# Squares moved from PSUM to SBUF and weighed half a block at a time, with a five-slot gather ring and a double-buffered sum bank

A Trainium2 kernel in raw Bass, reviewed for correctness before it was run.

## The reference

~~~python
import numpy as np
import jax
import jax.numpy as jnp
def _softmax(x, axis=-1):
    return jax.nn.softmax(x, axis=axis)
def _gelu(x):
    return jax.nn.gelu(x, approximate=True)
def _silu(x):
    return jax.nn.silu(x)
def _sigmoid(x):
    return jax.nn.sigmoid(x)
def _layernorm(x, axis=-1, eps=1e-05):
    m = jnp.mean(x, axis=axis, keepdims=True)
    v = jnp.var(x, axis=axis, keepdims=True)
    return (x - m) / jnp.sqrt(v + eps)
def _scatter_add(tgt, idx, src, axis=0):
    return tgt.at[idx].add(src)
def _segment_sum(src, seg, n):
    return jax.ops.segment_sum(src, seg, n)
kernel_name = 'mk_rec_standalone_d1_rec_r8_ffe0c0'
def setup_inputs(seed: int=0):
    np.random.seed(seed)
    _w = jnp.asarray
    def _rec_inputs():
        import jax
        import jax.numpy as jnp
        _rk = jax.random.key(seed)
        r_xv = -9.80646e-05 + 1.00041 * jax.random.normal(jax.random.fold_in(_rk, 1), (2048, 32), jnp.float32)
        r_xi = jnp.stack([jax.random.randint(jax.random.fold_in(jax.random.fold_in(_rk, 2), 0), (2048,), 0, 1250, jnp.int32), jax.random.randint(jax.random.fold_in(jax.random.fold_in(_rk, 2), 1), (2048,), 0, 1250, jnp.int32), jax.random.randint(jax.random.fold_in(jax.random.fold_in(_rk, 2), 2), (2048,), 0, 1250, jnp.int32), jax.random.randint(jax.random.fold_in(jax.random.fold_in(_rk, 2), 3), (2048,), 3, 1250, jnp.int32), jax.random.randint(jax.random.fold_in(jax.random.fold_in(_rk, 2), 4), (2048,), 0, 1250, jnp.int32), jax.random.randint(jax.random.fold_in(jax.random.fold_in(_rk, 2), 5), (2048,), 0, 1250, jnp.int32), jax.random.randint(jax.random.fold_in(jax.random.fold_in(_rk, 2), 6), (2048,), 0, 1250, jnp.int32), jax.random.randint(jax.random.fold_in(jax.random.fold_in(_rk, 2), 7), (2048,), 0, 1250, jnp.int32), jax.random.randint(jax.random.fold_in(jax.random.fold_in(_rk, 2), 8), (2048,), 0, 1250, jnp.int32), jax.random.randint(jax.random.fold_in(jax.random.fold_in(_rk, 2), 9), (2048,), 0, 1250, jnp.int32), jax.random.randint(jax.random.fold_in(jax.random.fold_in(_rk, 2), 10), (2048,), 1, 1250, jnp.int32), jax.random.randint(jax.random.fold_in(jax.random.fold_in(_rk, 2), 11), (2048,), 1, 1250, jnp.int32), jax.random.randint(jax.random.fold_in(jax.random.fold_in(_rk, 2), 12), (2048,), 0, 9999, jnp.int32), jax.random.randint(jax.random.fold_in(jax.random.fold_in(_rk, 2), 13), (2048,), 0, 1250, jnp.int32), jax.random.randint(jax.random.fold_in(jax.random.fold_in(_rk, 2), 14), (2048,), 0, 1250, jnp.int32), jax.random.randint(jax.random.fold_in(jax.random.fold_in(_rk, 2), 15), (2048,), 2, 1250, jnp.int32), jax.random.randint(jax.random.fold_in(jax.random.fold_in(_rk, 2), 16), (2048,), 0, 1250, jnp.int32), jax.random.randint(jax.random.fold_in(jax.random.fold_in(_rk, 2), 17), (2048,), 0, 1250, jnp.int32), jax.random.randint(jax.random.fold_in(jax.random.fold_in(_rk, 2), 18), (2048,), 0, 1250, jnp.int32), jax.random.randint(jax.random.fold_in(jax.random.fold_in(_rk, 2), 19), (2048,), 0, 1250, jnp.int32), jax.random.randint(jax.random.fold_in(jax.random.fold_in(_rk, 2), 20), (2048,), 0, 1250, jnp.int32), jax.random.randint(jax.random.fold_in(jax.random.fold_in(_rk, 2), 21), (2048,), 0, 1250, jnp.int32), jax.random.randint(jax.random.fold_in(jax.random.fold_in(_rk, 2), 22), (2048,), 0, 1250, jnp.int32), jax.random.randint(jax.random.fold_in(jax.random.fold_in(_rk, 2), 23), (2048,), 0, 1250, jnp.int32), jax.random.randint(jax.random.fold_in(jax.random.fold_in(_rk, 2), 24), (2048,), 0, 1250, jnp.int32), jax.random.randint(jax.random.fold_in(jax.random.fold_in(_rk, 2), 25), (2048,), 1, 1250, jnp.int32), jax.random.randint(jax.random.fold_in(jax.random.fold_in(_rk, 2), 26), (2048,), 1, 1250, jnp.int32), jax.random.randint(jax.random.fold_in(jax.random.fold_in(_rk, 2), 27), (2048,), 2, 9999, jnp.int32), jax.random.randint(jax.random.fold_in(jax.random.fold_in(_rk, 2), 28), (2048,), 0, 1250, jnp.int32), jax.random.randint(jax.random.fold_in(jax.random.fold_in(_rk, 2), 29), (2048,), 0, 1250, jnp.int32), jax.random.randint(jax.random.fold_in(jax.random.fold_in(_rk, 2), 30), (2048,), 1, 1250, jnp.int32), jax.random.randint(jax.random.fold_in(jax.random.fold_in(_rk, 2), 31), (2048,), 0, 1250, jnp.int32)], axis=1)
        return (r_xv, r_xi)
    r_xv, r_xi = _rec_inputs()
    def _L0_rec_setup():
        import jax, jax.numpy as jnp
        import numpy as np
        F = 32
        V = 1250
        D = 496
        H = 1024
        OUT = 1
        B = 2048
        key = jax.random.key(seed)
        ks = jax.random.split(key, 8)
        xv = jax.random.normal(ks[0], (B, F), dtype=jnp.float32)
        xi = jax.random.randint(ks[1], (B, F), 0, V, dtype=jnp.int64)
        emb = jax.random.normal(ks[2], (F, V, D), dtype=jnp.float32) * 0.05
        W1 = jax.random.normal(ks[3], (F, H), dtype=jnp.float32) * (1.0 / np.sqrt(F))
        b1 = jax.random.normal(ks[4], (H,), dtype=jnp.float32) * 0.01
        W2 = jax.random.normal(ks[5], (H + D, OUT), dtype=jnp.float32) * (1.0 / np.sqrt(H + D))
        b2 = jax.random.normal(ks[6], (OUT,), dtype=jnp.float32) * 0.01
        return {'xv': xv, 'xi': xi, 'emb': emb, 'W1': W1, 'b1': b1, 'W2': W2, 'b2': b2}
    _L0_rec_all = _L0_rec_setup()
    _L0_rec_in = {k: v for k, v in _L0_rec_all.items() if k in ('emb', 'W1', 'b1', 'W2', 'b2')}
    del _L0_rec_all
    return {'r_xv': r_xv, 'r_xi': r_xi, 'L0_rec_emb': _L0_rec_in['emb'], 'L0_rec_W1': _L0_rec_in['W1'], 'L0_rec_b1': _L0_rec_in['b1'], 'L0_rec_W2': _L0_rec_in['W2'], 'L0_rec_b2': _L0_rec_in['b2']}
def reference(r_xv, r_xi, L0_rec_emb, L0_rec_W1, L0_rec_b1, L0_rec_W2, L0_rec_b2):
    import jax
    import jax.numpy as jnp
    def _L0_rec_ref(xv, xi, emb, W1, b1, W2, b2):
        import jax, jax.numpy as jnp
        import numpy as np
        F = 32
        V = 1250
        D = 496
        H = 1024
        OUT = 1
        B = 2048
        gathered = jax.vmap(lambda table, idx: table[idx], in_axes=(0, 1), out_axes=1)(emb, xi)
        e = gathered * xv[:, :, None]
        s = jnp.sum(e, axis=1)
        qi = 0.5 * (s * s - jnp.sum(e * e, axis=1))
        h = jax.nn.relu(xv @ W1 + b1)
        x = jnp.concatenate([qi, h], axis=1)
        return x @ W2 + b2
    y = _L0_rec_ref(r_xv, r_xi, L0_rec_emb, L0_rec_W1, L0_rec_b1, L0_rec_W2, L0_rec_b2)
    return y
_drawn_inputs = setup_inputs
def setup_inputs(seed=0):
    import zlib
    import numpy as np
    out = dict(_drawn_inputs(seed))
    spreads = {}
    factors = {'L0_rec_b1': 6.749}
    for name, (base, spread) in spreads.items():
        noise = np.random.default_rng([zlib.crc32(name.encode()), seed]).standard_normal(out[name].shape)
        drawn = base * np.exp(spread * noise) if base else spread * noise
        out[name] = jnp.asarray(drawn.astype(out[name].dtype))
    for name, factor in factors.items():
        out[name] = (out[name] * factor).astype(out[name].dtype)
    return out
~~~

## The kernel before

This version passed the check below.

~~~python
from contextlib import ExitStack
import concourse.bass as bass
from concourse import mybir
ALU = mybir.AluOpType
ACT = mybir.ActivationFunctionType
F32 = mybir.dt.float32
I32 = mybir.dt.int32
P = 128
GROUPS = 4
COLS = P // GROUPS
def fm_kernel(nc, index, value, value_t, emb, w1, b1, w2, b2, out):
    fields, batch = value_t.shape
    rows, dim = emb.shape
    vocab = rows // fields
    hidden = w1.shape[1]
    per = P // COLS
    blocks = batch // P
    quads = fields // per
    gathers = index.shape[1]
    in_block = quads * GROUPS
    halves = hidden // 512
    pairs = 2
    pair_arrived = 16 * GROUPS // pairs
    freed = 2
    in_summed = quads // freed
    lines = blocks * GROUPS
    assert per * quads == fields and gathers == blocks * in_block and dim <= 512
    assert lines <= P and halves == 2
    with ExitStack() as ctx:
        def sb(name, shape, dt=F32):
            return ctx.enter_context(nc.sbuf_tensor(name, shape, dt))
        def psum(name, shape):
            return ctx.enter_context(nc.psum_tensor(name, shape, F32))
        def sem(name):
            return ctx.enter_context(nc.semaphore(name))
        index_raw = sb("index_raw", [P, gathers], I32)
        index_wrap = sb("index_wrap", [P, gathers])
        index_rows = sb("index_rows", [P, gathers], I32)
        values = sb("values", [P, 2, gathers])
        first_row = sb("first_row", [P, in_block])
        column_less_row = sb("column_less_row", [P, COLS])
        own_sample = sb("own_sample", [P, COLS])
        own_group = sb("own_group", [P, GROUPS])
        weights = sb("weights", [P, 2, in_block, COLS])
        gathered = sb("gathered", [P, quads, GROUPS, dim])
        weighted = sb("weighted", [P, GROUPS + 1, dim])
        weighted_hidden = sb("weighted_hidden", [P, halves, 512])
        w2_all = sb("w2_all", [P, dim + hidden])
        b2_all = sb("b2_all", [P, 1])
        w1_b1 = sb("w1_b1", [fields + 1, hidden])
        value_rows = sb("value_rows", [fields + 1, batch])
        sum_squared = sb("sum_squared", [P, dim])
        norms = sb("norms", [P, blocks, quads, GROUPS])
        norm_lines = sb("norm_lines", [P, blocks, GROUPS])
        hidden_part = sb("hidden_part", [P, blocks])
        sum_part = sb("sum_part", [P, blocks])
        hidden_lines = sb("hidden_lines", [P, blocks, GROUPS])
        sum_lines = sb("sum_lines", [P, blocks, GROUPS])
        y = sb("y", [lines, COLS])
        squares = psum("squares", [P, GROUPS, 512])
        sum_ps = psum("sum_ps", [P, 512])
        hidden_ps = psum("hidden_ps", [P, halves, 512])
        y_ps = psum("y_ps", [P, 512])
        first_loaded = sem("first_loaded")
        index_loaded = sem("index_loaded")
        values_loaded = sem("values_loaded")
        w1_loaded = sem("w1_loaded")
        w2_loaded = sem("w2_loaded")
        rows_known = sem("rows_known")
        setup = sem("setup")
        index_ready = sem("index_ready")
        weights_ready = sem("weights_ready")
        fetched = [[sem(f"fetched{s}_{half}") for half in range(pairs)] for s in range(quads)]
        squared = sem("squared")
        normed = sem("normed")
        summed = sem("summed")
        sum_squared_ready = sem("sum_squared_ready")
        sum_squared_used = sem("sum_squared_used")
        ones_ready = sem("ones_ready")
        hidden_ready = sem("hidden_ready")
        hidden_used = sem("hidden_used")
        hidden_lines_ready = sem("hidden_lines_ready")
        norm_lines_ready = sem("norm_lines_ready")
        sum_lines_ready = sem("sum_lines_ready")
        y_summed = sem("y_summed")
        y_ready = sem("y_ready")
        stored = sem("stored")
        block = ctx.enter_context(nc.Block())
        @block.sync
        def _(sp):
            sp.dma_start(index_raw[:, 0:in_block], index[:, 0:in_block]).then_inc(first_loaded, 16)
            sp.dma_start(values[:, 0], value).then_inc(values_loaded, 16)
            sp.dma_start(index_raw[:, in_block:gathers], index[:, in_block:]
                         ).then_inc(index_loaded, 16)
            sp.dma_start(w2_all[:], w2.rearrange("n o -> o n").to_broadcast([P, dim + hidden])
                         ).then_inc(w2_loaded, 16)
            sp.dma_start(b2_all[:], b2.to_broadcast([P, 1])).then_inc(w2_loaded, 16)
            sp.wait_ge(y_ready, 1)
            sp.dma_start(out.rearrange("(l b) o -> l (b o)", b=COLS), y[:]).then_inc(stored, 16)
            sp.wait_ge(stored, 16)
        @block.gpsimd
        def _(pool):
            for f in range(per):
                nc.gpsimd.iota(first_row[f * COLS:(f + 1) * COLS, :], [[per * vocab, quads], [0, GROUPS]],
                               base=f * vocab, channel_multiplier=0,
                               allow_small_or_imprecise_dtypes=True).then_inc(rows_known, 1)
            pool.wait_ge(rows_known, per)
            for f in range(per):
                nc.gpsimd.iota(column_less_row[f * COLS:(f + 1) * COLS, :], [[1, COLS]], base=0,
                               channel_multiplier=-1,
                               allow_small_or_imprecise_dtypes=True).then_inc(rows_known, 1)
            for i in range(blocks):
                if i < 2:
                    pool.wait_ge(index_ready, i + 1)
                for s in range(quads):
                    if i > 0 and s % freed == 0:
                        pool.wait_ge(summed, (i - 1) * in_summed + s // freed + 1)
                    for j in range(GROUPS):
                        g = i * in_block + s * GROUPS + j
                        nc.gpsimd.indirect_dma_start(
                            out=gathered[:, s, j, :], out_offset=None, in_=emb,
                            in_offset=bass.IndirectOffsetOnAxis(ap=index_rows[:, g:g + 1], axis=0),
                        ).then_inc(fetched[s][j // pairs], 16)
        @block.scalar
        def _(act):
            act.dma_start(w1_b1[0:fields, :], w1).then_inc(w1_loaded, 16)
            act.dma_start(w1_b1[fields:fields + 1, :], b1).then_inc(w1_loaded, 16)
            act.dma_start(value_rows[0:fields, :], value_t).then_inc(w1_loaded, 16)
            def square_sums(i):
                act.wait_ge(summed, (i + 1) * in_summed)
                if i > 0:
                    act.wait_ge(sum_squared_used, i)
                nc.scalar.activation(sum_squared[:], sum_ps[:, 0:dim],
                                     ACT.Square).then_inc(sum_squared_ready, 1)
            for i in range(blocks):
                for s in range(quads):
                    if i + s > 0:
                        act.wait_ge(normed, i * quads + s)
                    for half in range(pairs):
                        pair = slice(pairs * half, pairs * half + pairs)
                        act.wait_ge(fetched[s][half], (i + 1) * pair_arrived)
                        nc.scalar.activation(squares[:, pair, 0:dim],
                                             gathered[:, s, pair], ACT.Square).then_inc(squared, 1)
                    if s == 0 and i > 0:
                        square_sums(i - 1)
            square_sums(blocks - 1)
        @block.tensor
        def _(pe):
            pe.wait_ge(w1_loaded, 48)
            for i in range(blocks):
                pe.wait_ge(weights_ready, i + 1)
                for s in range(quads):
                    if i == blocks - 1 and s == quads - 1:
                        for half in range(pairs):
                            pe.wait_ge(fetched[s][half], (i + 1) * pair_arrived)
                    else:
                        pe.wait_ge(squared, (i * quads + s + 1) * pairs)
                    if s == 0 and i > 0:
                        pe.wait_ge(sum_squared_ready, i)
                    for j in range(GROUPS):
                        last = nc.tensor.matmul(sum_ps[j * COLS:(j + 1) * COLS, 0:dim],
                                                weights[:, i % 2, s * GROUPS + j, :],
                                                gathered[:, s, j, :],
                                                start=(s == 0), stop=(s == quads - 1),
                                                tile_position=(0, j * COLS))
                    if s % freed == freed - 1:
                        last.then_inc(summed, 1)
                    if s == 2:
                        if i == 0:
                            pe.wait_ge(ones_ready, 1)
                        else:
                            pe.wait_ge(hidden_used, i)
                        for h in range(halves):
                            last = nc.tensor.matmul(hidden_ps[:, h, :], value_rows[:, i * P:(i + 1) * P],
                                                    w1_b1[:, h * 512:(h + 1) * 512],
                                                    start=True, stop=True)
                        last.then_inc(hidden_ready, 1)
            def add_lines(part, first, last):
                return nc.tensor.matmul(y_ps[0:lines, 0:COLS], part[:].rearrange("p i j -> p (i j)"),
                                        own_sample[:], start=first, stop=last)
            pe.wait_ge(hidden_lines_ready, 1)
            add_lines(hidden_lines, True, False)
            pe.wait_ge(norm_lines_ready, 1)
            add_lines(norm_lines, False, False)
            pe.wait_ge(sum_lines_ready, 1)
            add_lines(sum_lines, False, True).then_inc(y_summed, 1)
        @block.vector
        def _(dve):
            done = [0]
            def step(instruction):
                done[0] += 1
                instruction.then_inc(setup, 1)
                dve.wait_ge(setup, done[0])
            def rows_of(first, last):
                columns = slice(first * in_block, last * in_block)
                by_block = [P, last - first, in_block]
                step(nc.vector.tensor_scalar(index_wrap[:, columns], index_raw[:, columns], 0.0,
                                             float(vocab), ALU.is_lt, ALU.mult))
                step(nc.vector.scalar_tensor_tensor(
                    index_wrap[:, columns], index_raw[:, columns], float(vocab - 1),
                    index_wrap[:, columns], ALU.min, ALU.add))
                nc.vector.scalar_tensor_tensor(
                    index_rows[:, columns].rearrange("p (i g) -> p i g", g=in_block),
                    index_wrap[:, columns].rearrange("p (i g) -> p i g", g=in_block), 0.0,
                    first_row[:].unsqueeze(1).to_broadcast(by_block),
                    ALU.max, ALU.add).then_inc(index_ready, 1)
            def refill_weights(i):
                nc.vector.scalar_tensor_tensor(
                    weights[:, i % 2],
                    y_ps[:, P:P + COLS].unsqueeze(1).to_broadcast([P, in_block, COLS]), 1.0,
                    values[:, 0, i * in_block:(i + 1) * in_block].unsqueeze(2).to_broadcast(
                        [P, in_block, COLS]),
                    ALU.mult, ALU.mult).then_inc(weights_ready, 1)
            def weigh_sums(i):
                dve.wait_ge(sum_squared_ready, i + 1)
                nc.vector.scalar_tensor_tensor(
                    weighted[:, GROUPS], sum_squared[:], 0.5, w2_all[:, 0:dim], ALU.mult, ALU.mult,
                    accum_out=sum_part[:, i:i + 1]).then_inc(sum_squared_used, 1)
            def by_line(part, lines_of, first, last):
                count = [P, last - first, GROUPS]
                return nc.vector.tensor_tensor(
                    lines_of[:, first:last], part[:, first:last].unsqueeze(2).to_broadcast(count),
                    own_group[:].unsqueeze(1).to_broadcast(count), ALU.mult)
            def add_quads(first, last):
                return nc.vector.tensor_reduce(
                    norm_lines[:, first:last], norms[:, first:last].rearrange("p i s j -> p i j s"),
                    mybir.AxisListType.X, ALU.add)
            dve.wait_ge(rows_known, per)
            dve.wait_ge(first_loaded, 16)
            rows_of(0, 1)
            dve.wait_ge(rows_known, 2 * per)
            nc.vector.tensor_scalar(own_sample[:], column_less_row[:], 0.0, None, ALU.is_equal)
            step(nc.vector.tensor_scalar(y_ps[:, P:P + COLS], column_less_row[:], 0.0, None,
                                         ALU.is_equal))
            dve.wait_ge(values_loaded, 16)
            refill_weights(0)
            step(nc.vector.scalar_tensor_tensor(values[:, 1], values[:, 0], -0.5, values[:, 0],
                                                ALU.mult, ALU.mult))
            dve.wait_ge(index_loaded, 16)
            rows_of(1, blocks)
            step(nc.vector.memset(own_group[:], 0.0))
            for j in range(GROUPS):
                last = nc.vector.memset(own_group[j * COLS:(j + 1) * COLS, j:j + 1], 1.0)
            step(last)
            dve.wait_ge(w1_loaded, 48)
            nc.vector.memset(value_rows[fields:fields + 1, :], 1.0).then_inc(ones_ready, 1)
            dve.wait_ge(w2_loaded, 32)
            for i in range(blocks):
                for s in range(quads):
                    for j in range(GROUPS):
                        g = i * in_block + s * GROUPS + j
                        if j % pairs == 0:
                            dve.wait_ge(squared, (i * quads + s) * pairs + j // pairs + 1)
                        last = nc.vector.scalar_tensor_tensor(
                            weighted[:, j], squares[:, j, 0:dim], values[:, 1, g:g + 1],
                            w2_all[:, 0:dim], ALU.mult, ALU.mult,
                            accum_out=norms[:, i, s, j:j + 1])
                    last.then_inc(normed, 1)
                    if s == 1 and i > 0:
                        weigh_sums(i - 1)
                    if s == 3 and i + 1 < blocks:
                        if i > 0:
                            dve.wait_ge(summed, i * in_summed)
                        refill_weights(i + 1)
                    if s == 4:
                        dve.wait_ge(hidden_ready, i + 1)
                        nc.vector.scalar_tensor_tensor(
                            weighted_hidden[:], hidden_ps[:], 0.0,
                            w2_all[:, dim:].rearrange("p (h c) -> p h c", h=halves),
                            ALU.max, ALU.mult, accum_out=hidden_part[:, i:i + 1]
                            ).then_inc(hidden_used, 1)
                    if i == blocks - 1 and s == 5:
                        dve.wait_ge(hidden_used, blocks)
                        by_line(hidden_part, hidden_lines, 0, blocks).then_inc(hidden_lines_ready, 1)
                        dve.wait_ge(sum_squared_used, blocks - 1)
                        by_line(sum_part, sum_lines, 0, blocks - 1)
                        dve.wait_ge(normed, (blocks - 1) * quads)
                        add_quads(0, blocks - 1)
            dve.wait_ge(normed, blocks * quads)
            add_quads(blocks - 1, blocks).then_inc(norm_lines_ready, 1)
            weigh_sums(blocks - 1)
            dve.wait_ge(sum_squared_used, blocks)
            by_line(sum_part, sum_lines, blocks - 1, blocks).then_inc(sum_lines_ready, 1)
            dve.wait_ge(y_summed, 1)
            nc.vector.tensor_scalar(y[:], y_ps[0:lines, 0:COLS], b2_all[0:lines, :], None, ALU.add
                                    ).then_inc(y_ready, 1)
def kernel(r_xv, r_xi, L0_rec_emb, L0_rec_W1, L0_rec_b1, L0_rec_W2, L0_rec_b2):
    import numpy as np
    import concourse.bacc as bacc
    from concourse.bass_utils import run_bass_kernel_spmd
    batch, fields = r_xv.shape
    per = P // COLS
    quads = fields // per
    def by_gather(a):
        a = np.asarray(a).reshape(batch // P, GROUPS, COLS, quads, per)
        return np.ascontiguousarray(a.transpose(4, 2, 0, 3, 1).reshape(P, -1))
    emb = np.asarray(L0_rec_emb)
    arrays = {
        "index": by_gather(r_xi),
        "value": by_gather(r_xv),
        "value_t": np.ascontiguousarray(np.asarray(r_xv).T),
        "emb": emb.reshape(-1, emb.shape[2]),
        "w1": np.asarray(L0_rec_W1),
        "b1": np.asarray(L0_rec_b1).reshape(1, -1),
        "w2": np.asarray(L0_rec_W2),
        "b2": np.asarray(L0_rec_b2).reshape(1, 1),
    }
    nc = bacc.Bacc("TRN2", target_bir_lowering=False, num_devices=1)
    args = [nc.dram_tensor(n, a.shape, mybir.dt.from_np(a.dtype), kind="ExternalInput").ap()
            for n, a in arrays.items()]
    out = nc.dram_tensor("out", (batch, 1), F32, kind="ExternalOutput").ap()
    fm_kernel(nc, *args, out)
    return run_bass_kernel_spmd(nc, [arrays], core_ids=[0]).results[0]["out"]
~~~

## The change

The factorization-machine kernel is rearranged so that gathers, squaring, sums and weighing overlap more loosely. ScalarE now applies each field value as the activation's per-partition scale and writes squares into a two-half SBUF buffer, so VectorE can weigh four quads in one instruction against a PSUM copy of `w2`. Gathered rows go through a ring of five quad slots, each freed once ScalarE and TensorE have both read it, and `sum_ps` gets two banks so one block's sums can be squared while the next accumulates. The final quad keeps finer semaphores to shorten the tail.

~~~diff
--- before.py
+++ after.py
@@ -19,14 +19,14 @@
     gathers = index.shape[1]
     in_block = quads * GROUPS
     halves = hidden // 512
     pairs = 2
-    pair_arrived = 16 * GROUPS // pairs
-    freed = 2
-    in_summed = quads // freed
+    slots = 5
+    deep = quads // 2
+    all_quads = blocks * quads
     lines = blocks * GROUPS
     assert per * quads == fields and gathers == blocks * in_block and dim <= 512
-    assert lines <= P and halves == 2
+    assert lines <= P and halves == 2 and deep == 4
     with ExitStack() as ctx:
         def sb(name, shape, dt=F32):
             return ctx.enter_context(nc.sbuf_tensor(name, shape, dt))
         def psum(name, shape):
@@ -35,31 +35,33 @@
             return ctx.enter_context(nc.semaphore(name))
         index_raw = sb("index_raw", [P, gathers], I32)
         index_wrap = sb("index_wrap", [P, gathers])
         index_rows = sb("index_rows", [P, gathers], I32)
-        values = sb("values", [P, 2, gathers])
+        values = sb("values", [P, gathers])
         first_row = sb("first_row", [P, in_block])
         column_less_row = sb("column_less_row", [P, COLS])
         own_sample = sb("own_sample", [P, COLS])
         own_group = sb("own_group", [P, GROUPS])
         weights = sb("weights", [P, 2, in_block, COLS])
-        gathered = sb("gathered", [P, quads, GROUPS, dim])
-        weighted = sb("weighted", [P, GROUPS + 1, dim])
+        gathered = sb("gathered", [P, slots, GROUPS, dim])
+        squares = sb("squares", [P, 2, GROUPS, deep, dim])
+        weighted = sb("weighted", [P, dim])
+        weights_sum = sb("weights_sum", [P, blocks])
         weighted_hidden = sb("weighted_hidden", [P, halves, 512])
         w2_all = sb("w2_all", [P, dim + hidden])
         b2_all = sb("b2_all", [P, 1])
         w1_b1 = sb("w1_b1", [fields + 1, hidden])
         value_rows = sb("value_rows", [fields + 1, batch])
         sum_squared = sb("sum_squared", [P, dim])
-        norms = sb("norms", [P, blocks, quads, GROUPS])
+        norms = sb("norms", [P, blocks + 1, 2, GROUPS])
         norm_lines = sb("norm_lines", [P, blocks, GROUPS])
         hidden_part = sb("hidden_part", [P, blocks])
         sum_part = sb("sum_part", [P, blocks])
         hidden_lines = sb("hidden_lines", [P, blocks, GROUPS])
         sum_lines = sb("sum_lines", [P, blocks, GROUPS])
         y = sb("y", [lines, COLS])
-        squares = psum("squares", [P, GROUPS, 512])
-        sum_ps = psum("sum_ps", [P, 512])
+        w2_ps = psum("w2_ps", [P, 512])
+        sum_ps = psum("sum_ps", [P, 2, 512])
         hidden_ps = psum("hidden_ps", [P, halves, 512])
         y_ps = psum("y_ps", [P, 512])
         first_loaded = sem("first_loaded")
         index_loaded = sem("index_loaded")
@@ -69,10 +71,12 @@
         rows_known = sem("rows_known")
         setup = sem("setup")
         index_ready = sem("index_ready")
         weights_ready = sem("weights_ready")
-        fetched = [[sem(f"fetched{s}_{half}") for half in range(pairs)] for s in range(quads)]
+        fetched = [sem(f"fetched{s}") for s in range(slots)]
+        last_fetched = [sem(f"last_fetched{half}") for half in range(pairs)]
         squared = sem("squared")
+        last_squared = sem("last_squared")
         normed = sem("normed")
         summed = sem("summed")
         sum_squared_ready = sem("sum_squared_ready")
         sum_squared_used = sem("sum_squared_used")
@@ -88,9 +92,9 @@
         block = ctx.enter_context(nc.Block())
         @block.sync
         def _(sp):
             sp.dma_start(index_raw[:, 0:in_block], index[:, 0:in_block]).then_inc(first_loaded, 16)
-            sp.dma_start(values[:, 0], value).then_inc(values_loaded, 16)
+            sp.dma_start(values[:], value).then_inc(values_loaded, 16)
             sp.dma_start(index_raw[:, in_block:gathers], index[:, in_block:]
                          ).then_inc(index_loaded, 16)
             sp.dma_start(w2_all[:], w2.rearrange("n o -> o n").to_broadcast([P, dim + hidden])
                          ).then_inc(w2_loaded, 16)
@@ -112,60 +116,73 @@
             for i in range(blocks):
                 if i < 2:
                     pool.wait_ge(index_ready, i + 1)
                 for s in range(quads):
-                    if i > 0 and s % freed == 0:
-                        pool.wait_ge(summed, (i - 1) * in_summed + s // freed + 1)
+                    n = i * quads + s
+                    if n >= slots:
+                        pool.wait_ge(squared, n - slots + 1)
+                        pool.wait_ge(summed, n - slots + 1)
                     for j in range(GROUPS):
                         g = i * in_block + s * GROUPS + j
+                        arrival = last_fetched[j // pairs] if n == all_quads - 1 else fetched[n % slots]
                         nc.gpsimd.indirect_dma_start(
-                            out=gathered[:, s, j, :], out_offset=None, in_=emb,
+                            out=gathered[:, n % slots, j, :], out_offset=None, in_=emb,
                             in_offset=bass.IndirectOffsetOnAxis(ap=index_rows[:, g:g + 1], axis=0),
-                        ).then_inc(fetched[s][j // pairs], 16)
+                        ).then_inc(arrival, 16)
         @block.scalar
         def _(act):
             act.dma_start(w1_b1[0:fields, :], w1).then_inc(w1_loaded, 16)
             act.dma_start(w1_b1[fields:fields + 1, :], b1).then_inc(w1_loaded, 16)
             act.dma_start(value_rows[0:fields, :], value_t).then_inc(w1_loaded, 16)
+            def square(n, j):
+                i, s = n // quads, n % quads
+                g = i * in_block + s * GROUPS + j
+                return nc.scalar.activation(squares[:, s // deep, j, s % deep],
+                                            gathered[:, n % slots, j], ACT.Square,
+                                            scale=values[:, g:g + 1])
             def square_sums(i):
-                act.wait_ge(summed, (i + 1) * in_summed)
+                act.wait_ge(summed, (i + 1) * quads)
                 if i > 0:
                     act.wait_ge(sum_squared_used, i)
-                nc.scalar.activation(sum_squared[:], sum_ps[:, 0:dim],
+                nc.scalar.activation(sum_squared[:], sum_ps[:, i % 2, 0:dim],
                                      ACT.Square).then_inc(sum_squared_ready, 1)
-            for i in range(blocks):
-                for s in range(quads):
-                    if i + s > 0:
-                        act.wait_ge(normed, i * quads + s)
-                    for half in range(pairs):
-                        pair = slice(pairs * half, pairs * half + pairs)
-                        act.wait_ge(fetched[s][half], (i + 1) * pair_arrived)
-                        nc.scalar.activation(squares[:, pair, 0:dim],
-                                             gathered[:, s, pair], ACT.Square).then_inc(squared, 1)
-                    if s == 0 and i > 0:
-                        square_sums(i - 1)
+            act.wait_ge(values_loaded, 16)
+            for n in range(all_quads - 1):
+                i, s = n // quads, n % quads
+                if s % deep == 0 and i > 0:
+                    act.wait_ge(normed, (i - 1) * 2 + s // deep + 1)
+                act.wait_ge(fetched[n % slots], (n // slots + 1) * 16 * GROUPS)
+                for j in range(GROUPS):
+                    last = square(n, j)
+                last.then_inc(squared, 1)
+                if s == 3 and i > 0:
+                    square_sums(i - 1)
+            for j in range(GROUPS):
+                if j % pairs == 0:
+                    act.wait_ge(last_fetched[j // pairs], 16 * pairs)
+                square(all_quads - 1, j).then_inc(last_squared, 1)
             square_sums(blocks - 1)
         @block.tensor
         def _(pe):
             pe.wait_ge(w1_loaded, 48)
             for i in range(blocks):
                 pe.wait_ge(weights_ready, i + 1)
+                if i > 1:
+                    pe.wait_ge(sum_squared_ready, i - 1)
                 for s in range(quads):
-                    if i == blocks - 1 and s == quads - 1:
+                    n = i * quads + s
+                    if n < all_quads - 1:
+                        pe.wait_ge(fetched[n % slots], (n // slots + 1) * 16 * GROUPS)
+                    else:
                         for half in range(pairs):
-                            pe.wait_ge(fetched[s][half], (i + 1) * pair_arrived)
-                    else:
-                        pe.wait_ge(squared, (i * quads + s + 1) * pairs)
-                    if s == 0 and i > 0:
-                        pe.wait_ge(sum_squared_ready, i)
+                            pe.wait_ge(last_fetched[half], 16 * pairs)
                     for j in range(GROUPS):
-                        last = nc.tensor.matmul(sum_ps[j * COLS:(j + 1) * COLS, 0:dim],
+                        last = nc.tensor.matmul(sum_ps[j * COLS:(j + 1) * COLS, i % 2, 0:dim],
                                                 weights[:, i % 2, s * GROUPS + j, :],
-                                                gathered[:, s, j, :],
+                                                gathered[:, n % slots, j, :],
                                                 start=(s == 0), stop=(s == quads - 1),
                                                 tile_position=(0, j * COLS))
-                    if s % freed == freed - 1:
-                        last.then_inc(summed, 1)
+                    last.then_inc(summed, 1)
                     if s == 2:
                         if i == 0:
                             pe.wait_ge(ones_ready, 1)
                         else:
@@ -207,25 +224,27 @@
             def refill_weights(i):
                 nc.vector.scalar_tensor_tensor(
                     weights[:, i % 2],
                     y_ps[:, P:P + COLS].unsqueeze(1).to_broadcast([P, in_block, COLS]), 1.0,
-                    values[:, 0, i * in_block:(i + 1) * in_block].unsqueeze(2).to_broadcast(
+                    values[:, i * in_block:(i + 1) * in_block].unsqueeze(2).to_broadcast(
                         [P, in_block, COLS]),
-                    ALU.mult, ALU.mult).then_inc(weights_ready, 1)
+                    ALU.mult, ALU.mult, accum_out=weights_sum[:, i:i + 1]).then_inc(weights_ready, 1)
             def weigh_sums(i):
                 dve.wait_ge(sum_squared_ready, i + 1)
                 nc.vector.scalar_tensor_tensor(
-                    weighted[:, GROUPS], sum_squared[:], 0.5, w2_all[:, 0:dim], ALU.mult, ALU.mult,
+                    weighted[:], sum_squared[:], 0.5, w2_ps[:, 0:dim], ALU.mult, ALU.mult,
                     accum_out=sum_part[:, i:i + 1]).then_inc(sum_squared_used, 1)
             def by_line(part, lines_of, first, last):
                 count = [P, last - first, GROUPS]
                 return nc.vector.tensor_tensor(
                     lines_of[:, first:last], part[:, first:last].unsqueeze(2).to_broadcast(count),
                     own_group[:].unsqueeze(1).to_broadcast(count), ALU.mult)
-            def add_quads(first, last):
-                return nc.vector.tensor_reduce(
-                    norm_lines[:, first:last], norms[:, first:last].rearrange("p i s j -> p i j s"),
-                    mybir.AxisListType.X, ALU.add)
+            def weigh_squares(i, half, j, quads_of, norm):
+                of = squares[:, half, j, quads_of]
+                return nc.vector.scalar_tensor_tensor(
+                    of, of, -0.5, w2_ps[:, 0:dim].unsqueeze(1).to_broadcast(
+                        [P, quads_of.stop - quads_of.start, dim]),
+                    ALU.mult, ALU.mult, accum_out=norm)
             dve.wait_ge(rows_known, per)
             dve.wait_ge(first_loaded, 16)
             rows_of(0, 1)
             dve.wait_ge(rows_known, 2 * per)
@@ -233,10 +252,8 @@
             step(nc.vector.tensor_scalar(y_ps[:, P:P + COLS], column_less_row[:], 0.0, None,
                                          ALU.is_equal))
             dve.wait_ge(values_loaded, 16)
             refill_weights(0)
-            step(nc.vector.scalar_tensor_tensor(values[:, 1], values[:, 0], -0.5, values[:, 0],
-                                                ALU.mult, ALU.mult))
             dve.wait_ge(index_loaded, 16)
             rows_of(1, blocks)
             step(nc.vector.memset(own_group[:], 0.0))
             for j in range(GROUPS):
@@ -244,44 +261,53 @@
             step(last)
             dve.wait_ge(w1_loaded, 48)
             nc.vector.memset(value_rows[fields:fields + 1, :], 1.0).then_inc(ones_ready, 1)
             dve.wait_ge(w2_loaded, 32)
+            step(nc.vector.tensor_copy(w2_ps[:, 0:dim], w2_all[:, 0:dim]))
             for i in range(blocks):
-                for s in range(quads):
+                dve.wait_ge(squared, i * quads + deep)
+                for j in range(GROUPS):
+                    last = weigh_squares(i, 0, j, slice(0, deep), norms[:, i, 0, j:j + 1])
+                last.then_inc(normed, 1)
+                if i > 0:
+                    weigh_sums(i - 1)
+                if i + 1 < blocks:
+                    if i > 0:
+                        dve.wait_ge(summed, i * quads)
+                    refill_weights(i + 1)
+                dve.wait_ge(hidden_ready, i + 1)
+                nc.vector.scalar_tensor_tensor(
+                    weighted_hidden[:], hidden_ps[:], 0.0,
+                    w2_all[:, dim:].rearrange("p (h c) -> p h c", h=halves),
+                    ALU.max, ALU.mult, accum_out=hidden_part[:, i:i + 1]).then_inc(hidden_used, 1)
+                if i + 1 < blocks:
+                    dve.wait_ge(squared, (i + 1) * quads)
                     for j in range(GROUPS):
-                        g = i * in_block + s * GROUPS + j
-                        if j % pairs == 0:
-                            dve.wait_ge(squared, (i * quads + s) * pairs + j // pairs + 1)
-                        last = nc.vector.scalar_tensor_tensor(
-                            weighted[:, j], squares[:, j, 0:dim], values[:, 1, g:g + 1],
-                            w2_all[:, 0:dim], ALU.mult, ALU.mult,
-                            accum_out=norms[:, i, s, j:j + 1])
+                        last = weigh_squares(i, 1, j, slice(0, deep), norms[:, i, 1, j:j + 1])
                     last.then_inc(normed, 1)
-                    if s == 1 and i > 0:
-                        weigh_sums(i - 1)
-                    if s == 3 and i + 1 < blocks:
-                        if i > 0:
-                            dve.wait_ge(summed, i * in_summed)
-                        refill_weights(i + 1)
-                    if s == 4:
-                        dve.wait_ge(hidden_ready, i + 1)
-                        nc.vector.scalar_tensor_tensor(
-                            weighted_hidden[:], hidden_ps[:], 0.0,
-                            w2_all[:, dim:].rearrange("p (h c) -> p h c", h=halves),
-                            ALU.max, ALU.mult, accum_out=hidden_part[:, i:i + 1]
-                            ).then_inc(hidden_used, 1)
-                    if i == blocks - 1 and s == 5:
-                        dve.wait_ge(hidden_used, blocks)
-                        by_line(hidden_part, hidden_lines, 0, blocks).then_inc(hidden_lines_ready, 1)
-                        dve.wait_ge(sum_squared_used, blocks - 1)
-                        by_line(sum_part, sum_lines, 0, blocks - 1)
-                        dve.wait_ge(normed, (blocks - 1) * quads)
-                        add_quads(0, blocks - 1)
-            dve.wait_ge(normed, blocks * quads)
-            add_quads(blocks - 1, blocks).then_inc(norm_lines_ready, 1)
-            weigh_sums(blocks - 1)
+            end = blocks - 1
+            dve.wait_ge(hidden_used, blocks)
+            by_line(hidden_part, hidden_lines, 0, blocks).then_inc(hidden_lines_ready, 1)
+            dve.wait_ge(sum_squared_used, end)
+            by_line(sum_part, sum_lines, 0, end)
+            dve.wait_ge(normed, 2 * end)
+            nc.vector.tensor_tensor(norm_lines[:, 0:end], norms[:, 0:end, 0], norms[:, 0:end, 1], ALU.add)
+            dve.wait_ge(squared, all_quads - 2)
+            for j in range(GROUPS):
+                weigh_squares(end, 1, j, slice(0, deep - 2), norms[:, end, 1, j:j + 1])
+            dve.wait_ge(squared, all_quads - 1)
+            for j in range(GROUPS):
+                weigh_squares(end, 1, j, slice(deep - 2, deep - 1), norms[:, blocks, 0, j:j + 1])
+            for j in range(GROUPS):
+                dve.wait_ge(last_squared, j + 1)
+                last = weigh_squares(end, 1, j, slice(deep - 1, deep), norms[:, blocks, 1, j:j + 1])
+            last.then_inc(normed, 1)
+            dve.wait_ge(normed, 2 * end + 2)
+            nc.vector.tensor_reduce(norm_lines[:, end], norms[:, end:].rearrange("p i h j -> p j (i h)"),
+                                    mybir.AxisListType.X, ALU.add).then_inc(norm_lines_ready, 1)
+            weigh_sums(end)
             dve.wait_ge(sum_squared_used, blocks)
-            by_line(sum_part, sum_lines, blocks - 1, blocks).then_inc(sum_lines_ready, 1)
+            by_line(sum_part, sum_lines, end, blocks).then_inc(sum_lines_ready, 1)
             dve.wait_ge(y_summed, 1)
             nc.vector.tensor_scalar(y[:], y_ps[0:lines, 0:COLS], b2_all[0:lines, :], None, ALU.add
                                     ).then_inc(y_ready, 1)
 def kernel(r_xv, r_xi, L0_rec_emb, L0_rec_W1, L0_rec_b1, L0_rec_W2, L0_rec_b2):
~~~

## The check

The check is the build for the chip, then a run in the instruction-level simulator with its race detector on. The run must end, and the outputs must be finite and agree with the reference within bounds. The ways it can end:

A. it passes
B. a data race: two accesses to the same memory (SBUF, PSUM or DRAM) that nothing orders, a PSUM bank conflict among them
C. a semaphore race: a wait that different increments can meet, or an increment or clear that is not ordered with a wait and can change what the wait sees
D. deadlock or hang: instructions wait on each other for ever, whether the build finds the cycle, the simulator stops, or the run times out
E. NaN or inf turns up in an output or on the way
F. wrong values: finite, but they differ from the reference by more than the check allows
G. a read of memory that was never written or still holds another tile's data, or an access out of bounds
H. the build refuses the kernel: no space, an operand or instruction that the hardware rules do not allow, or a check of the builder such as low-precision accumulation
I. the chip stops the program with an error

## The review, before the run

With real sizes: `blocks` = 16, `quads` = 8, `in_block` = 32, `all_quads` = 128, `dim` = 496.

**Gather ring (most change).** Quad n writes slot n % 5 after `pool.wait_ge(squared, n - slots + 1)` and the same wait on `summed`.
- Both semaphores now rise once per quad, so they prove that ScalarE and TensorE have finished quad n-5. The increment sits on the j = 3 instruction and covers j = 0..2 by in-order completion. The old kernel relied on this for `summed` and `normed`.
- Each generation adds 4×16 = 64 to `fetched[n % slots]`, and both readers wait for `(n // slots + 1) * 16 * GROUPS`. Slot 1 ends at n = 126: 26 generations, 1664.
- The next generation cannot increment until both waits of the old one have passed, so no wait can be met early.
- Quad 127 would use slot 2, last held by quad 122 (wait 123). It counts on `last_fetched`: two DMAs per half, 32 against `16 * pairs`.

**`squares` in SBUF.** ScalarE writes half h of block i after `normed >= (i-1)*2 + h + 1`.
- VectorE raises `normed` to 2i+1 after half 0 and 2i+2 after half 1, which matches.
- VectorE reads after `squared >= 8i+4` or `8(i+1)`. Its in-place output uses the same access pattern as its input.
- In the tail, waits of 126 and 127 and then `last_squared` 1..4 expose positions 0:2, 2 and 3. These ranges are disjoint from what ScalarE is still writing.
- `normed` totals 16+15+1 = 32, the value of `2 * end + 2`.

**PSUM.** The tensors take 1+2+2+1 = 6 banks.
- TensorE returns to a `sum_ps` bank in block i after `sum_squared_ready >= i-1`, which means `square_sums(i-2)` has read it.
- `w2_ps` belongs to VectorE alone, and its copy is followed by a `step` wait. Each VectorE instruction takes at most one PSUM tensor input, within the PSUM page's limit in the Trainium skill.
- `y_ps` is written by TensorE only after `hidden_lines_ready`, later than the last `refill_weights`.

**Other reuse.**
- `weights[:, (i+1) % 2]` is refilled after `summed >= 8i`, when block i-1 is done.
- `sum_squared` and `weighted` are ordered by the `sum_squared_ready`/`sum_squared_used` round trip.
- `weighted_hidden` is ordered through `hidden_used` and `hidden_ready`.
- The removed `step` after `refill_weights(0)` protected only `values[:, 1]`, which is gone. ScalarE now waits on `values_loaded` itself.

**Deadlock.**
- VectorE block i needs `square_sums(i-1)`, which ScalarE runs after quad 8i+3 and after `summed >= 8i`. TensorE block i-1 needs weights refilled in VectorE block i-2.
- `hidden_ready` i+1 needs TensorE at s = 2 of block i, whose weights and `hidden_used` come from VectorE block i-1.
- Quads 0..4 load with no slot wait, so block 0 reaches `squared >= 4`. Every dependency points to earlier work.

**Values and shapes.**
- Square(v·e), weighed by -0.5·w2, equals the former v² factor. A per-partition [P,1] scale is a normal ACTIVATE operand (ScalarE page of the Trainium skill).
- `norms` has 17 rows. Rows 15 and 16 hold the four partial sums of the last block.
- `"p i h j -> p j (i h)"` merges strides 8 and 4 with count 2, which collapse cleanly to 4 values per group.
- Rows 0..14 add their two halves after `normed >= 30`.
- `weights_sum` is written in separate columns and never read.
- No element is read unwritten: `w2_ps` is read only over 0:dim.

**Space.** `gathered` takes 39,680 bytes and `squares` 63,488; the total is about 148 KB per partition, below the SBUF page's usable figure of about 208 KiB.

**Least trust.** The five-slot ring deserves the least trust, because two consumers, shared semaphores and the special last quad meet there. Its counts close. The next place is the merged `rearrange` in the last `tensor_reduce`, should the builder refuse it.

A 0.88, B 0.04, C 0.02, D 0.01, E 0.005, F 0.015, G 0.01, H 0.015, I 0.005.
Forecast: A.

## The result

The version passed the check.

## An earlier try

An earlier version of this change failed with a data race:

~~~text
RaceCondition: Single-core race (core 0)
WRITE(weights_sum) without proper synchronization with prior op WRITE(weights_sum) which is DVE instruction #21, but this WRITE is only synchronized with DVE instructions through #20.
Prior Instruction I-3345 : DVE TensorScalarPtr out=[dt.float32@weights_set+1024:[[2048, 128], [1, 1024]], dt.float32@weights_sum_set:[[1, 128], [1, 1]]] in=[dt.float32@y_ps_set+128:[[512, 128], [0, 32], [1, 32]], 1, dt.float32@values_set+32:[[512, 128], [1, 32], [0, 32]]] op0=AluOpType.mult reverse0=False op1=AluOpType.mult reverse1=False apply_transpose=False is_tensor_scalar_addr=False is_scalar_tensor_tensor=True is_tensor_tensor_scan=False negate_second_output=False  update:S[weights_ready]++1
[cut]
~~~

From that version to this one:

~~~diff
--- before.py
+++ after.py
@@ -45,7 +45,7 @@
         gathered = sb("gathered", [P, slots, GROUPS, dim])
         squares = sb("squares", [P, 2, GROUPS, deep, dim])
         weighted = sb("weighted", [P, dim])
-        weights_sum = sb("weights_sum", [P, 1])
+        weights_sum = sb("weights_sum", [P, blocks])
         weighted_hidden = sb("weighted_hidden", [P, halves, 512])
         w2_all = sb("w2_all", [P, dim + hidden])
         b2_all = sb("b2_all", [P, 1])
@@ -227,7 +227,7 @@
                     y_ps[:, P:P + COLS].unsqueeze(1).to_broadcast([P, in_block, COLS]), 1.0,
                     values[:, i * in_block:(i + 1) * in_block].unsqueeze(2).to_broadcast(
                         [P, in_block, COLS]),
-                    ALU.mult, ALU.mult, accum_out=weights_sum[:]).then_inc(weights_ready, 1)
+                    ALU.mult, ALU.mult, accum_out=weights_sum[:, i:i + 1]).then_inc(weights_ready, 1)
             def weigh_sums(i):
                 dve.wait_ge(sum_squared_ready, i + 1)
                 nc.vector.scalar_tensor_tensor(
~~~

## Why

**The unread sum (decided by a run).** `refill_weights` now carries `accum_out=weights_sum[:, i:i + 1]`. Nothing reads `weights_sum`, but each refill writes it. The two versions differ only in that column: the earlier one declared `weights_sum` as `[P, 1]` and wrote `weights_sum[:]` each time, and the detector stopped it with WRITE against WRITE.

The report's prior instruction has `weights_set+1024` and `values_set+32`, so it is `refill_weights(1)`. A count of VectorE instructions agrees:
- 3 in `rows_of(0, 1)`, then `own_sample` and the `y_ps` pattern: 5
- `refill_weights(0)`: 6
- `rows_of(1, blocks)`: 7 to 9
- five memsets of `own_group`: 10 to 14
- the memset of `value_rows`: 15; the copy to `w2_ps`: 16
- four `weigh_squares` of trip 0: 17 to 20
- `refill_weights(1)`: 21

The next refill is `refill_weights(2)`, in trip 1. Before it VectorE waits for `squared` 12, and ScalarE had passed `normed` 1, which instruction 20 raises. That gives "only synchronized with DVE instructions through #20". `dve.wait_ge(summed, i * quads)` asks for 8, which is block 0 only. TensorE waits for `weights_ready` 2 only before block 1, so no wait of VectorE here rests on instruction 21. Program order on one engine did not count. `refill_weights(0)` and `refill_weights(1)` were separated by `step` waits.

With `[P, blocks]` each refill has its own column and no pair overlaps. The other output, `weights[:, i % 2]`, repeats two refills apart, and there `summed` gives the order.

**The ring.** Pool waits for both `squared` and `summed` at `n - slots + 1`, so quad n-5 has been read by ScalarE and TensorE before its slot is refilled. `fetched` rises by 64 per generation and both readers wait for `(n // slots + 1) * 16 * GROUPS`. Dropping the `summed` wait would let a gather overwrite rows TensorE still needs (not run).

**Halves of `squares`.** ScalarE waits for `normed >= (i - 1) * 2 + s // deep + 1` before reusing a half. VectorE raises `normed` once per half, on the fourth instruction (for the last half of the last block, on the twelfth). The report's "through #20" shows that the detector treats an increment on a compute instruction as covering the earlier compute instructions of its engine. A threshold one lower would race (not run).

**Sum banks.** `pe.wait_ge(sum_squared_ready, i - 1)` for `i > 1` means the sums of block i-2 have been read before their bank restarts.

**Repeated scratch.** `weighted` is also rewritten every block, as `weights_sum` was. Its order comes through another engine: `weigh_sums` waits for `sum_squared_ready`, and `square_sums(i)` waits for `sum_squared_used` i. `weighted_hidden` has the same loop through `hidden_used` and `hidden_ready`.

**The tail.** `normed` ends at 15×2 + 1 + 1 = 32, which is `2 * end + 2`, so the final reduction sees all four partial sums. The separate columns of `norms` keep the three tail stages from overwriting each other.

**Not settled.** The earlier run stopped at its first race, so it says nothing about later places. The pass covers them as a whole, and no run isolates the ring, the halves or the tail.

## On a chip

The pass does not show chip timing or a chip comparison. The Trainium skill's PSUM page says that two engines on one bank and quadrant at once raise an error on the chip. By the code's waits TensorE, ScalarE and VectorE take turns on `sum_ps`, `hidden_ps` and `y_ps`, and only VectorE touches `w2_ps`; no chip run is shown.

## The review in hindsight

The forecast was right, and the ring, half and tail counts hold. The line that mattered most was "`weights_sum` is written in separate columns and never read." It is true, and it is the fact that separates this version from the one that raced. It was filed under values and shapes, without asking what orders one refill after the previous one. From `refill_weights(1)` on, the answer is nothing but program order, which the detector did not count: the code shows `summed` waiting only for the block before, and TensorE taking `weights_ready` later. So the separate columns carried the safety. The list "Other reuse" has no entry for this buffer, which is right for this version because no column is written twice, and "The five-slot ring deserves the least trust" pointed at a place that is fully ordered.

## What to carry to other kernels

An `accum_out` that nobody reads is still a write, and successive VectorE writes to one address count as a race when no wait or explicit drain ties them. When a change adds an extra output to a repeated instruction, give each trip its own column, or trace a semaphore path from the last write back to that engine. A wait proves only what its increments followed: a semaphore raised by a block may predate the write in question.
